# A change to a kernel

A Trainium2 kernel in raw Bass. Each change is traced through the code before it is run; then its result is given, and at the end why.

## The inputs

From the reference program:

~~~python
kernel_name = 'mk_cond_seq_d2_seqx_r8_4e9589'
~~~

The reference program's inputs, by name, type and shape:

~~~text
x: float32 [16, 128, 144]
cond_1152: float32 [16, 144]
L0_cond_w_adaln: float32 [144, 864]
L0_cond_b_adaln: float32 [864]
L0_cond_w_qkv: float32 [144, 432]
L0_cond_b_qkv: float32 [432]
L0_cond_w_proj: float32 [144, 144]
L0_cond_b_proj: float32 [144]
L0_cond_w_gate: float32 [144, 4]
L0_cond_w1: float32 [4, 144, 576]
L0_cond_b1: float32 [4, 576]
L0_cond_w2: float32 [4, 576, 144]
L0_cond_b2: float32 [4, 144]
L1_cond_ln1_w: float32 [144]
L1_cond_ln1_b: float32 [144]
L1_cond_wq: float32 [144, 144]
L1_cond_wk: float32 [144, 144]
L1_cond_wv: float32 [144, 144]
L1_cond_wo: float32 [144, 144]
L1_cond_wo_b: float32 [144]
L1_cond_ln2_w: float32 [144]
L1_cond_ln2_b: float32 [144]
L1_cond_fc1_w: float32 [144, 576]
L1_cond_fc1_b: float32 [576]
L1_cond_fc2_w: float32 [576, 144]
L1_cond_fc2_b: float32 [144]
L1_cond_ada_w: float32 [144, 864]
L1_cond_ada_b: float32 [864]
~~~

## The kernel

This version passes the check below. Parts that the changes do not touch are left out, as marked.

~~~python
from contextlib import ExitStack
import concourse.bass as bass
from concourse import mybir
ALU = mybir.AluOpType
ACT = mybir.ActivationFunctionType
AX = mybir.AxisListType
F32 = mybir.dt.float32
F32R = mybir.dt.float32r
BF16 = mybir.dt.bfloat16
P = 128
BATCH, SEQ, C = 16, 128, 144
HEADS, HD = 16, 9
EXPERTS, HID = 4, 576
SCALE = HD ** -0.5
EPS = (1e-6, 1e-5)
CM = P
CR = C - CM
SLOT = 32
NS = P // SLOT
G = 4
NG = BATCH // G
# ... lines 22 to 28 stand in the diff
MROWS = SROWS + 2
CT = HD * HEADS
ROWS8 = 8 * HEADS
VW = 32
MT0 = EXPERTS * HID // P
MT1 = 5
MSET = (0, 1, 3, 4)
def build(nc, x, cond, w_adaln, b_adaln, w_qkv, b_qkv, w_proj, b_proj, w_gate, w1, b1, w2, b2,
          ln1_w, ln1_b, wq, wk, wv, wo, wo_b, ln2_w, ln2_b, fc1_w, fc1_b, fc2_w, fc2_b,
          ada_w, ada_b, out):
    qk_dram = nc.dram_tensor("qk_scratch", [G, 2, PARTS, CT, SEQ], BF16).ap()
    gate_dram = nc.dram_tensor("gate_scratch", [2, 2, BATCH, C], F32).ap()
    with ExitStack() as ctx:
        def sb(name, shape, dt=F32):
            return ctx.enter_context(nc.sbuf_tensor(name, shape, dt))
        def sem(name):
            return ctx.enter_context(nc.semaphore(name))
        bank = [ctx.enter_context(nc.psum_tensor(f"bank{i}", [P, 512], F32)) for i in range(8)]
        S_BANK, ST_BANK, O_BANK, PREP, SMALL = (0, 1), (2, 3), (4, 5), bank[6], bank[7]
        MOD_BANK = (bank[0][:, 0:P], PREP[:, 0:P])
        GATE_BANK = (bank[4][:, 0:2 * C], PREP[:, P:P + 2 * C])
        START_BANK = (PREP, bank[1], bank[2])
# ... lines 51 to 78 left out
        g_att = sb("g_att", [P, G, C])
        g_mlp = sb("g_mlp", [P, G, C])
# ... lines 81 to 119 left out
        QA = sb("QA", [P, G, HEADS, SEQ], BF16)
        KA = sb("KA", [P, G, HEADS, SEQ], BF16)
        V = sb("V", [P, G, HEADS, VW])
        v_last = sb("v_last", [P, C])
        mx = sb("mx", [P, HEADS])
        mp = sb("mp", [P, 2, HEADS], BF16)
        mT = sb("mT", [2 * HEADS, SEQ], BF16)
# ... lines 127 to 130 left out
        aT = sb("aT", [P, SEQ])
        aTr = sb("aTr", [CR + 1, SEQ])
# ... lines 133 to 135 left out
        lmax = sb("lmax", [P, G])
        beat = sb("beat", [P, EXPERTS, G, EXPERTS])
        cnt = sb("cnt", [P, G, EXPERTS])
        sel = sb("sel", [P, G, EXPERTS])
        dl = sb("dl", [P, G, EXPERTS])
        ex = sb("ex", [P, G, EXPERTS])
        es = sb("es", [P, G, EXPERTS])
        den = sb("den", [P, G])
        rden = sb("rden", [P, G])
        cw = sb("cw", [P, G, EXPERTS])
        bw2 = sb("bw2", [P, 2, C])
        bias2 = sb("bias2", [P, 2, C])
        acc = sb("acc", [P, C])
        names = """ld_x0 ld_x ld_c ld_ada0 ld_ada1 ld_ln ld_qkv0 ld_qkv1 ld_wo ld_w1 ld_f1 ld_w2
            zeroed pooled silu cond_T cond_c mod_mm mod_done gate_c gate_st wsplit qk_weights split_s
# ... lines 151 to 157 stand in the diff
        qk_ld = [sem(f"qk_ld{j}") for j in range(G)]
        def need(eng, name, value):
            if isinstance(value, int) and value <= 0:
                return
            eng.wait_ge(s[name], value)
        def xt(t):
            return xs[:, bass.ds(t * C, C)] if not isinstance(t, int) else xs[:, t * C:(t + 1) * C]
        def col(tile, ph, t):
            return tile[:, ph, t:t + 1] if isinstance(t, int) else tile[:, ph, bass.ds(t, 1)]
        def following(ph, g):
            if isinstance(g, int) and g == NG - 1:
                return (ph + 1, 0) if ph < 3 else None
            return ph, g + 1
        def attention_order(first, last, mod_too=False):
            tail = mlp_prefix(last)
            for pos in range(0 if first else -AHEAD, QUADS * (G + 1) if last else QUADS * G - AHEAD):
                k, q = pos // QUADS, pos % QUADS
                own = k < G
                if pos + LEAD < QUADS * G or (own and not last):
# ... lines 177 to 184 stand in the diff
                    yield "LOAD", (0, 2)
                if pos - 1 < QUADS * G and not (first and pos == 0):
                    yield "PV", pos - 1
                if q == 2 and (k + 1 < G or (own and not last)):
                    yield "MAX_T", k + 1
                if not (first and k < 1) and q > 0:
# ... lines 191 to 216 stand in the diff
        def mlp_prefix(last):
            if not last:
                return None
            return [[("MLP", s_) for s_ in part] for part in
                    (OVERLAP[0:2], OVERLAP[2:3], OVERLAP[3:4], OVERLAP[4:])]
        OVERLAP = [("GATE_LOAD", 0), ("UP", 0), ("UP", 1), ("UP", 2), ("UP", 3), ("NORM", 1), ("NORM_APPLY", 1)]
        def attention_start(L):
            if L == 0:
                for t in range(3):
                    yield "QK", t
                    yield "QK_PARTS", t
                for j in range(G):
                    yield "LOAD", (0, j)
                yield "V", (0, 0)
                yield "V", (0, 1)
            yield "NORM", 1
            yield "NORM_APPLY", 1
            for p in range(LEAD):
                yield "MAX", p
                if p == 2:
                    yield "H_MAIN", 1
                if p == 4:
                    yield "H_REST", 1
# ... lines 240 to 246 stand in the diff
                if not (last and L == 1):
                    yield "NORM", 1
                    yield "NORM_APPLY", 1
            tiles = MT0 if L == 0 else MT1
            for m in range(tiles):
                if L == 0 and m == 4:
                    yield "LOGITS", 0
                if not (first and m < 4):
                    yield "UP", m
                if L == 0 and m == 6:
                    yield "LOGITS_T", 0
                if L == 0 and m == 10:
                    yield "MIX", 0
            if L == 1:
                between = {0: [("H_MAIN", 1)], 1: [("H_REST", 1)], 2: [("H_SPLIT", 1)]}
            else:
                between = {1: [("H_MAIN", 1)], 2: [("H_REST", 1)], 3: [("H_SPLIT", 1)]}
            if last:
                between = {-1: [("H_MAIN", 1)], 0: [("H_REST", 1)], 1: [("H_SPLIT", 1)],
                           2: [("START", ("QK", 0))],
                           3: [("START", ("QK_PARTS", 0)), ("START", ("QK", 1))],
                           4: [("START", ("QK_PARTS", 1)), ("START", ("QK", 2))],
                           5: [("START", ("QK_PARTS", 2)), ("START", ("V", (0, 0)))]
                           + [("START", ("LOAD", (0, j))) for j in range(G)],
                           6: [("START", ("V", (0, 1)))]} if L == 0 else {}
# ... lines 272 to 275 left out
        def phases(eng, setup, attention, mlp):
# ... lines 277 to 285 left out
            for L in range(2):
                for what, i in attention_start(L):
                    attention(what, i, L, 0, True)
                group(attention_order(True, False, mod_too=L == 0), attention, L, 0)
                with eng.Fori(1, NG - 1) as g:
                    group(attention_order(False, False), attention, L, g)
                group(attention_order(False, True), attention, L, NG - 1)
                group(mlp_order(L, True, False), mlp, L, 0)
                with eng.Fori(1, NG - 1) as g:
                    group(mlp_order(L, False, False), mlp, L, g)
                group(mlp_order(L, False, True), mlp, L, NG - 1)
        def after(ph, g):
            return (ph + 1, 0) if isinstance(g, int) and g == NG - 1 else (ph, g + 1)
        def inputs_used(eng, ph, g):
            if isinstance(g, int) and g == 0:
                ph, g = ph - 1, NG
            if ph in (0, 2):
                need(eng, "v_mm", 2 * (NG * (ph // 2) + g))
# ... lines 304 to 314 left out
        def _(sp):
# ... lines 316 to 319 left out
            def load_ada(L, w, b):
                done = s[f"ld_ada{L}"]
                sp.dma_start(ada_m[L], w[0:CM, :]).then_inc(done, 16)
                sp.dma_start(ada_r[L][0:CR, :], w[CM:C, :]).then_inc(done, 16)
                sp.dma_start(ada_r[L][CR:CR + 1, :], b.unsqueeze(0)).then_inc(done, 16)
# ... lines 325 to 344 left out
            def load_late(step):
# ... lines 346 to 366 left out
                if step == 3:
# ... lines 368 to 377 left out
                    sp.dma_start(b2_sb[:, :, :], b2.partition_broadcast(P)).then_inc(s["ld_w2"], 16)
# ... lines 379 to 383 left out
            def wait_loads(a):
                if not isinstance(a, int) or a > 0:
                    sp.wait_ge(qk_ld[G - 1], QK_LOADS * a)
            def store_parts(a, t):
# ... lines 388 to 390 left out
                for which, lo, n, row in (((t - 1, 0, ROWS8, 0),) if t > 0 else
                                          ((0, 0, HEADS, ROWS8), (1, HEADS, HEADS, ROWS8))):
                    for p in range(PARTS):
                        sp.dma_start(qk_dram[:, which, p, row:row + n, :].rearrange("j c t -> c j t"),
                                     parts[lo:lo + n, t, p, :].rearrange("c (j t) -> c j t", j=G)
                                     ).then_inc(s["scr_w"], 16)
            def load_qk(a, j):
                slot_free = 16 * a - 16 + 4 * j + 4
                if not isinstance(a, int):
                    slot_free = sp.snap(slot_free)
                need(sp, "st_mm", slot_free)
                if j == 0:
                    need(sp, "scr_w", 192 * (a + 1))
                sp.dma_start(QA[0:SROWS, j, :, :].rearrange("p h t -> p (h t)"),
                             qk_dram[j, 0].rearrange("s (d h) t -> (s d) (h t)", h=HEADS)
                             .partition_broadcast(PARTS)).then_inc(qk_ld[j], 16)
                for p in range(PARTS):
                    r = p * PARTS * HD
# ... lines 409 to 419 stand in the diff
                             gates[:, L, :].rearrange("b (w c) -> b w c", w=2)).then_inc(s["gate_st"], 16)
                need(sp, "gate_st", 16 * (L + 1))
# ... lines 422 to 430 stand in the diff
                    if i == MOD_STEPS - 1:
                        store_gates(1)
                if L == 0 and what == "H_REST" and isinstance(g, int) and g == NG - 1:
                    load_late(3)
                nxt = a if start else a + 1
                if what == "QK_PARTS":
                    store_parts(nxt, i)
                if what == "LOAD":
                    load_qk(a + i[0], i[1])
# ... lines 440 to 446 stand in the diff
                    ov = out.rearrange("b p c -> p b c")
                    dst = ov[:, t:t + G, :] if isinstance(g, int) else ov[:, bass.ds(t, G), :]
                    src = xs[:, t * C:(t + G) * C] if isinstance(g, int) \
                        else xs[:, bass.ds(t * C, G * C)]
                    sp.dma_start(dst, src.rearrange("p (b c) -> p b c", c=C)).then_inc(s["st_out"], 16)
            phases(sp, lambda: None, attention, mlp)
            sp.wait_ge(s["st_out"], 16 * NG)
        @block.gpsimd
        def _(pool):
            gp = nc.gpsimd
            gp.memset(ident[:, :], 0.0)
            gp.memset(identb[:, :], 0.0)
            gp.memset(xr[:, :, :, :], 0.0)
            gp.memset(minus_half[:, :], -0.5)
            gp.memset(lnr[:, 0:1], 1.0)
# ... lines 462 to 469 left out
            gp.memset(V[:, :, :, :], 0.0).then_inc(s["pooled"], 1)
            pool.wait_ge(s["pooled"], 3)
            gp.memset(V[:, :, :, HD:HD + 1], 1.0)
# ... lines 473 to 479 left out
            def split(n, hi, lo, rest, src, srcr):
                gp.tensor_tensor(lo[:, :], src, hi[:, :].bitcast(F32),
# ... lines 482 to 487 left out
                                     ALU.subtract).then_inc(s["split_s"], 1)
                    pool.wait_ge(s["split_s"], 3 * n + 2 + i)
            def inverse_deviation(ph, g):
                n = NG * ph + g
                need(pool, "aggr_s", n + 1)
                gp.tensor_tensor(rstd[:, :], var_eps[:, :], minus_half[:, :],
                                 ALU.pow).then_inc(s["rstd_s"], 1)
            def part_c(a, t):
                n = rows(t)
                need(pool, "part_b", 3 * a + t + 1)
                gp.tensor_tensor(parts[0:n, t, 2, :], resid[0:n, :], parts[0:n, t, 1, :],
                                 ALU.subtract).then_inc(s["part_c"], 1)
            def attention(what, i, L, g, start=False):
                a = NG * L + g
                if what == "NORM":
# ... lines 503 to 509 stand in the diff
                    else:
                        split(1, wg_hi, wg_lo, wg_r, sg[:, :], sgr[:, :])
                        split(2, f1_hi, f1_lo, f1_r, sf, sfr)
            def mlp(what, i, L, g):
                if what == "NORM":
                    inverse_deviation(*after(2 * L + 1, g))
                if what != "MIX":
                    return
                if isinstance(g, int) and g == 0:
                    pool.wait_ge(s["ld_w2"], NW2)
                for j in range(G):
                    t = G * g + j
                    if j == 0:
                        need(pool, "cw_s", g + 1)
                    wcol = cw[:, j, :].unsqueeze(2).to_broadcast([P, EXPERTS, C])
# ... lines 525 to 541 left out
        def _(act):
            sc = nc.scalar
            def h_main(ph, g):
                n = NG * ph + g
                inputs_used(act, ph, g)
                if isinstance(n, int) and n == 0:
                    act.wait_ge(s["mod_read"], 1)
                need(act, "T_done", 2 * n + 1)
                for j in range(G):
                    t = G * g + j
                    last = sc.activation(h32[:, j * SEQ:(j + 1) * SEQ], PREP[:, j * SEQ:(j + 1) * SEQ],
                                         ACT.Identity, bias=col(b_main, ph, t), scale=col(a_main, ph, t))
                last.then_inc(s["h_main"], 1)
            def h_round(ph, g, rest):
                n = NG * ph + g
                if rest:
                    need(act, "h_rest", n + 1)
                    sc.copy(hR[:, :], r32[:, :]).then_inc(s["r_hi"], 1)
                else:
                    need(act, "h_main", n + 1)
                    sc.copy(hhi[:, :], h32[:, :]).then_inc(s["h_hi"], 1)
            def part_a(a, t, src):
                n = rows(t)
                if t == 0:
                    need(act, "scr_w", 192 * a)
                need(act, "qk_mm", 3 * a + t + 1)
                sc.copy(parts[0:n, t, 0, :], src[0:n, :]).then_inc(s["part_a"], 1)
            def part_b(a, t):
                n = rows(t)
                need(act, "part_r", 3 * a + t + 1)
                sc.copy(parts[0:n, t, 1, :], resid[0:n, :]).then_inc(s["part_b"], 1)
            def v_out(a, k):
                need(act, "v_mm", 2 * a + k + 1)
                if isinstance(a, int) and a == 0 and k == 0:
                    act.wait_ge(s["pooled"], 4)
                if k == 0:
                    need(act, "pv_mm", 16 * (a - 1) + 12)
                    sc.copy(V[:, 0:G - 1, :, 0:HD].rearrange("p j h d -> p (j h) d"),
                            PREP[:, 0:(G - 1) * C].rearrange("p (h d) -> p h d", d=HD)
# ... lines 581 to 587 stand in the diff
                sc.copy(V[:, G - 1, :, 0:HD],
                        v_last[:, :].rearrange("p (h d) -> p h d", d=HD)).then_inc(s["v3_ready"], 1)
            def m_out(B):
                need(act, "mt_mm", B + 1)
                need(act, "m_ld", 16 * B)
                sc.copy(mT[:, :], SMALL[0:2 * HEADS, 0:SEQ // 2].bitcast(BF16)).then_inc(s["mt_c"], 1)
            def m_store(B, j):
                need(act, "mt_c", B + 1)
                act.dma_start(QA[SROWS:MROWS, j, :, :], mT[:, :]).then_inc(s["m_ld"], 16)
            def exp_quad(qi, q):
                need(act, "st_mm", qi + 1)
                need(act, "pv_mm", qi - 1)
                sc.activation(pr[:, q % 2, :], bank[ST_BANK[q % 2]][:, :], ACT.Exp,
                              scale=SCALE).then_inc(s["exp_s"], 1)
            def o_out(B, j):
                need(act, "pv_mm", 4 * B + 4)
                need(act, "o_T", B)
                sc.copy(osb[:, :], bank[O_BANK[j % 2]][:, :]).then_inc(s["o_ev"], 1)
            def a_out(B, o_bank):
                need(act, "a_T", B + 1)
                need(act, "proj_mm", B)
                sc.copy(aT[:, :], o_bank[:, 0:SEQ])
                sc.copy(aTr[:, :], o_bank[0:CR + 1, SEQ:2 * SEQ]).then_inc(s["a_c"], 1)
            def gates_out(L):
                act.wait_ge(s["mod_mm"], 3 * L + 3)
                if L == 1:
                    act.wait_ge(s["mod_read"], 2)
                for w in range(2):
                    sc.copy(gates[:, L, w * C:(w + 1) * C],
                            GATE_BANK[L][0:BATCH, w * C:(w + 1) * C]).then_inc(s["gate_c"], 1)
            def setup():
                act.wait_ge(s["ld_c"], 16)
                sc.activation(c_tmp[:, C:2 * C], c_nat[:, 0:C], ACT.Exp, scale=-1.0).then_inc(s["silu"], 1)
                act.wait_ge(s["cond_T"], 1)
                sc.copy(cT[:, :], SMALL[:, 0:BATCH])
                sc.copy(cTr[:, :], SMALL[0:CR + 1, BATCH:2 * BATCH]).then_inc(s["cond_c"], 1)
            def attention(what, i, L, g, start=False):
                a = NG * L + g
# ... lines 626 to 636 left out
                if what == "V":
                    v_out(a + i[0], i[1])
                if what == "V3":
                    v_take(a)
                if what == "H_MAIN":
                    h_main(*after(2 * L, g))
                if what in ("H_REST", "H_SPLIT"):
                    h_round(*after(2 * L, g), what == "H_SPLIT")
                if what == "QK":
                    part_a(nxt, i, START_BANK[i] if start else PREP)
                if what == "QK_PARTS":
                    part_b(nxt, i)
                if what == "MOD" and i == MOD_STEPS - 1:
                    gates_out(1)
                if L == 0 and isinstance(g, int) and g == NG - 1:
                    if what == "NORM":
                        act.wait_ge(s["ld_w1"], 16 * (2 + 3 * NS))
# ... lines 654 to 660 stand in the diff
                            last = sc.copy(dst, src)
                        last.then_inc(s["wsplit"], 1)
            def mlp(what, i, L, g):
                if what == "LOGITS":
                    need(act, "gl_mm", g + 1)
                    need(act, "lg_T", g)
                    sc.copy(lgT[:, :], SMALL[0:EXPERTS, :]).then_inc(s["gl_c"], 1)
                if what == "UP" and L == 0:
                    if i == 0 and isinstance(g, int) and g == 0:
                        act.wait_ge(s["split_s"], 9)
                    if i == 0:
                        need(act, "w2_mm", 8 * g)
                    need(act, "w1_mm", MT0 * g + i + 1)
                    sc.activation(hid[:, i * GT:(i + 1) * GT], bank[i % 4][:, :],
                                  ACT.Gelu_apprx_tanh).then_inc(s["gelu"], 1)
                if what == "UP" and L == 1:
                    if i == 0:
                        need(act, "w2_mm", 8 * NG)
# ... lines 679 to 681 left out
                    dst = hid[:, i * GT:(i + 1) * GT] if i < 4 else hid4[0:n, :]
                    sc.activation(dst, bank[i % 4][0:n, :], ACT.Gelu).then_inc(s["f1_gelu"], 1)
                if what == "MIX":
                    need(act, "gate_e", g + 1)
                    sc.activation(ex[:, :, :], dl[:, :, :], ACT.Exp).then_inc(s["gate_x"], 1)
                if what == "H_MAIN":
                    h_main(*after(2 * L + 1, g))
                if what in ("H_REST", "H_SPLIT"):
                    h_round(*after(2 * L + 1, g), what == "H_SPLIT")
# ... lines 691 to 698 left out
        def _(dve):
            v = nc.vector
            done = [0]
            def step(ins):
                done[0] += 1
                ins.then_inc(s["mod_done"], 1)
                dve.wait_ge(s["mod_done"], done[0])
            def weights(L):
                dve.wait_ge(s["ld_qkv%d" % L], NQKV[L])
                for src, dst in ((sq[L], wp32), (sqr[L], wr32)):
                    sv = src[:, 0:2 * C].rearrange("p (w h d) -> p w d h", w=2, d=HD)
                    for w in range(2):
                        v.tensor_copy(dst[:, w * ROWS8:(w + 1) * ROWS8].rearrange("p (d h) -> p d h", d=8),
                                      sv[:, w, 0:8, :])
                    last = v.tensor_copy(dst[:, 2 * ROWS8:2 * C].rearrange("p (w h) -> p w h", w=2),
# ... lines 714 to 727 left out
            def modulation(L):
# ... lines 729 to 746 left out
                v.tensor_copy(c_tmp[:, 0:1], c_tmp[:, C:C + 1]).then_inc(s["mod_read"], 1)
            def norm(ph, g):
                n = NG * ph + g
                if ph == 0:
                    if isinstance(g, int) and g == 0:
# ... lines 752 to 754 left out
                elif ph == 2:
                    need(dve, "x_mlp", G * g + G)
                else:
                    need(dve, "x_att", BATCH * (ph // 2) + G * g + G)
# ... lines 759 to 774 left out
            def norm_apply(ph, g):
                n = NG * ph + g
                need(dve, "rstd_s", n + 1)
                need(dve, "T_done", 2 * n)
                if isinstance(n, int) and n == 0:
# ... lines 780 to 788 left out
            def h_rest(ph, g):
                n = NG * ph + g
                need(dve, "T_done", 2 * n + 2)
                inputs_used(dve, ph, g)
                for j in range(G):
                    t = G * g + j
                    last = v.tensor_scalar(r32[:, j * SEQ:(j + 1) * SEQ], PREP[:, j * SEQ:(j + 1) * SEQ],
                                           col(a_rest, ph, t), col(b_rest, ph, t), ALU.mult, ALU.add)
                last.then_inc(s["h_rest"], 1)
            def h_split(ph, g):
                n = NG * ph + g
# ... lines 800 to 802 left out
                half = slice(2 * SLOT, P)
                v.tensor_tensor(hR[half, :], r32[half, :], hR[half, :].bitcast(F32),
                                ALU.subtract).then_inc(s["h_ready"], 1)
            def part_r(a, t, src):
# ... lines 807 to 809 left out
                v.tensor_tensor(resid[0:n, :], src[0:n, :], parts[0:n, t, 0, :],
                                ALU.subtract).then_inc(s["part_r"], 1)
            def row_max(B, q):
# ... lines 813 to 815 left out
                v.tensor_reduce(mx[:, HQ * q:HQ * (q + 1)],
                                bank[S_BANK[q % 2]][:, :].rearrange("p (h k) -> p h k", k=SEQ),
                                AX.X, ALU.max).then_inc(s["max_s"], 1)
            def max_split(B):
                need(dve, "max_s", 4 * B + 4)
                need(dve, "mt_mm", B)
                v.tensor_copy(mp[:, 0, :], mx[:, :]).then_inc(s["msplit"], 1)
                need(dve, "msplit", 2 * B + 1)
                v.tensor_tensor(mp[:, 1, :], mx[:, :], mp[:, 0, :], ALU.subtract).then_inc(s["msplit"], 1)
                need(dve, "msplit", 2 * B + 2)
            def normalise(B, o_bank):
                need(dve, "o_T", B + 1)
                ov = o_bank[:, :].rearrange("p (h w) -> p h w", w=VW)
                v.reciprocal(rinv[:, :], ov[:, :, HD]).then_inc(s["rinv_s"], 1)
                need(dve, "rinv_s", B + 1)
                need(dve, "a_T", B)
                v.tensor_tensor(an[:, 0:C].rearrange("p (h d) -> p h d", d=HD), ov[:, :, 0:HD],
                                rinv[:, :].unsqueeze(2).to_broadcast([P, HEADS, HD]),
                                ALU.mult).then_inc(s["an_s"], 1)
# ... lines 835 to 842 stand in the diff
            def gating(g):
                n = 4 * g
                need(dve, "lg_T", g + 1)
                need(dve, "cw_b", g)
                v.tensor_copy(lg[:, :, :].rearrange("p j e -> p (j e)"),
                              SMALL[:, 0:G * EXPERTS]).then_inc(s["gate_s"], 1)
                need(dve, "gate_s", n + 1)
                v.tensor_reduce(lmax[:, :], lg[:, :, :], AX.X, ALU.max)
                for e in range(EXPERTS):
                    for lo, hi, op in ((0, e, ALU.is_gt), (e + 1, EXPERTS, ALU.is_ge)):
                        if lo < hi:
                            last = v.tensor_tensor(beat[:, e, :, lo:hi],
                                                   lg[:, :, e:e + 1].to_broadcast([P, G, hi - lo]),
                                                   lg[:, :, lo:hi], op)
                last.then_inc(s["gate_s"], 1)
                need(dve, "gate_s", n + 2)
# ... lines 859 to 861 left out
                v.tensor_reduce(cnt[:, :, :], beat[:, :, :, :].rearrange("p b j e -> p j e b"),
                                AX.X, ALU.add).then_inc(s["gate_s"], 1)
                need(dve, "gate_s", n + 3)
                v.tensor_scalar(sel[:, :, :], cnt[:, :, :], 1.5, None, ALU.is_lt).then_inc(s["gate_s"], 1)
                need(dve, "gate_s", n + 4)
            def mixing(g):
                need(dve, "gate_x", g + 1)
                v.tensor_tensor(es[:, :, :], ex[:, :, :], sel[:, :, :], ALU.mult).then_inc(s["cw_b"], 1)
                need(dve, "cw_b", g + 1)
                v.tensor_reduce(den[:, :], es[:, :, :], AX.X, ALU.add).then_inc(s["mix_s"], 1)
                need(dve, "mix_s", 2 * g + 1)
                v.reciprocal(rden[:, :], den[:, :]).then_inc(s["mix_s"], 1)
                need(dve, "mix_s", 2 * g + 2)
# ... lines 875 to 878 left out
            def experts_residual(g, j, pair):
                t = G * g + j
                if j == 0 and pair == 0:
                    need(dve, "cw_s", g + 1)
                    need(dve, "g_mlp_ld", 16 * (g + 1))
                if pair == 0:
                    need(dve, "b2_s", 3 * t + 3)
                for e in (2 * pair, 2 * pair + 1):
# ... lines 887 to 889 left out
                    src = bank[O_BANK[e // 2]][:, (e % 2) * C:(e % 2 + 1) * C]
                    v.scalar_tensor_tensor(acc[:, :], src, cw[:, j, e:e + 1],
# ... lines 892 to 896 left out
                v.tensor_tensor(tmp[:, :], acc[:, :], g_mlp[:, j, :], ALU.mult).then_inc(s["acc_g"], 1)
                need(dve, "acc_g", t + 1)
                v.tensor_tensor(xt(t), xt(t), tmp[:, :], ALU.add).then_inc(s["x_mlp"], 1)
            def mlp_residual(g, j):
                t = G * g + j
                if j == 0:
                    need(dve, "g_mlp_ld", 16 * (NG + g + 1))
                need(dve, *(("x_att", 2 * BATCH) if isinstance(t, int) and t == 0
                            else ("x_mlp", BATCH + t)))
                need(dve, "f2_mm", t + 1)
                v.tensor_tensor(tmp[:, :], bank[O_BANK[j % 2]][:, 0:C], g_mlp[:, j, :],
                                ALU.mult).then_inc(s["f2_t"], 1)
                need(dve, "f2_t", t + 1)
                v.tensor_tensor(xt(t), xt(t), tmp[:, :], ALU.add).then_inc(s["x_mlp"], 1)
# ... lines 911 to 930 left out
            def attention(what, i, L, g, start=False):
                a = NG * L + g
                B = G * a
                if what == "NORM":
# ... lines 935 to 937 left out
                if what == "H_REST":
                    h_rest(*after(2 * L, g))
                if what == "H_SPLIT":
                    h_split(*after(2 * L, g))
                if what == "QK":
                    part_r(a if start else a + 1, i, START_BANK[i] if start else PREP)
# ... lines 944 to 947 left out
                if what == "MOD" and i == MOD_STEPS - 1:
                    modulation(1)
                if L == 0 and what == "H_SPLIT" and isinstance(g, int) and g == NG - 1:
# ... lines 951 to 955 left out
            def mlp(what, i, L, g):
                if what == "NORM":
# ... lines 958 to 960 left out
                if what == "H_REST":
                    h_rest(*after(2 * L + 1, g))
                if what == "H_SPLIT":
# ... lines 964 to 975 left out
        def _(pe):
            te = nc.tensor
            def transposes(ph, g, rest):
                n = NG * ph + g
# ... lines 980 to 984 left out
                for j in range(G):
                    src = xr[:, j, :, :].rearrange("p s c -> p (s c)") if rest else xn[:, j, :]
                    last = te.transpose(PREP[:, j * SEQ:(j + 1) * SEQ], src, ident[:, :])
                last.then_inc(s["T_done"], 1)
            def product(dst, hi, lo, rest, cols):
                te.matmul(dst, lo[:, cols], hhi[:, :], start=True, stop=False)
                te.matmul(dst, hi[:, cols], hlo[:, :], start=False, stop=False)
                te.matmul(dst, rest[:, cols], hR[:, :], start=False, stop=False)
                return te.matmul(dst, hi[:, cols], hhi[:, :], start=False, stop=True)
            def qk(ph, g, a, L, t, dst):
                if t == 0:
                    need(pe, "h_ready", NG * ph + g + 1)
                    need(pe, "qk_weights", L + 1)
                if dst is PREP:
                    need(pe, "part_r", 3 * a + t)
                cols = slice((t - 1) * ROWS8, t * ROWS8) if t > 0 else slice(2 * ROWS8, 2 * C)
                product(dst[0:rows(t), :], wqk_hi[L], wqk_lo[L], wqk_r[L], cols).then_inc(s["qk_mm"], 1)
            def values(a, L, k):
# ... lines 1003 to 1011 stand in the diff
            def scores(a, B, j, q):
                qi = 4 * B + q
                need(pe, "max_s", qi - 1)
                if q == 0:
                    pe.wait_ge(qk_ld[j], QK_LOADS * (a + 1))
                for i in range(HQ):
                    h = HQ * q + i
                    last = te.matmul(bank[S_BANK[q % 2]][:, i * SEQ:(i + 1) * SEQ],
                                     QA[0:SROWS, j, h, :], KA[0:SROWS, j, h, :], start=True, stop=True)
                last.then_inc(s["s_mm"], 1)
            def scores_T(B, j, q):
                need(pe, "exp_s", 4 * B + q - 1)
                if q == 0:
                    need(pe, "m_ld", 16 * (B + 1))
                for i in range(HQ):
                    h = HQ * q + i
                    last = te.matmul(bank[ST_BANK[q % 2]][:, i * SEQ:(i + 1) * SEQ],
                                     KA[0:MROWS, j, h, :], QA[0:MROWS, j, h, :], start=True, stop=True)
                last.then_inc(s["st_mm"], 1)
            def weigh(a, B, j, q):
                need(pe, "exp_s", 4 * B + q + 1)
                if q == 0:
                    need(pe, "att_t", B - 1)
                    need(pe, *(("v3_ready", a + 1) if j == G - 1 else ("v_ready", 2 * a + 1)))
                for i in range(HQ):
                    last = te.matmul(bank[O_BANK[j % 2]][SLOT * i:SLOT * (i + 1), q * SEQ:(q + 1) * SEQ],
                                     V[:, j, HQ * q + i, :], pr[:, q % 2, i * SEQ:(i + 1) * SEQ],
                                     start=True, stop=True)
                last.then_inc(s["pv_mm"], 1)
            def out_T(B, o_bank):
                need(pe, "o_ev", B + 1)
                for q in range(QUADS):
                    last = te.transpose(o_bank[:, q * SEQ:(q + 1) * SEQ], osb[:, q * SEQ:(q + 1) * SEQ],
                                        ident[:, :])
                last.then_inc(s["o_T"], 1)
            def max_T(B):
                need(pe, "msplit", 2 * B + 2)
                need(pe, "mt_c", B)
                te.transpose(SMALL[0:2 * HEADS, 0:SEQ // 2].bitcast(BF16),
                             mp[:, :, :].rearrange("p s h -> p (s h)"), identb[:, :]).then_inc(s["mt_mm"], 1)
            def att_T(B, o_bank):
                need(pe, "an_s", B + 1)
                te.transpose(o_bank[:, 0:SEQ], an[:, 0:CM], ident[:, :])
                te.transpose(o_bank[0:CR + 1, SEQ:2 * SEQ], an[:, CM:C + 1], ident[:, :]).then_inc(s["a_T"], 1)
            def project(L, B, o_bank):
                need(pe, "a_c", B + 1)
                te.matmul(o_bank[:, 0:C], aTr[:, :], wo_r[L][:, :], start=True, stop=False)
                te.matmul(o_bank[:, 0:C], aT[:, :], wo_m[L][:, :], start=False,
                          stop=True).then_inc(s["proj_mm"], 1)
            def modulation(L, steps):
                pe.wait_ge(s[f"ld_ada{L}"], NADA)
                bk = MOD_BANK[L]
                def modulate(dst, lo, n):
                    te.matmul(dst, ada_m[L][:, lo:lo + n], cT[:, :], start=True, stop=False)
                    return te.matmul(dst, ada_r[L][:, lo:lo + n], cTr[:, :], start=False, stop=True)
                for i in steps:
# ... lines 1068 to 1076 left out
                    for w, k in enumerate((2, 5)):
                        dst = GATE_BANK[L][0:BATCH, w * C:(w + 1) * C]
                        te.matmul(dst, cT[:, :], ada_m[L][:, k * C:(k + 1) * C], start=True, stop=False)
                        te.matmul(dst, cTr[:, :], ada_r[L][:, k * C:(k + 1) * C], start=False,
                                  stop=True).then_inc(s["mod_mm"], 1)
            def setup():
                pe.wait_ge(s["pooled"], 2)
                pe.wait_ge(s["silu"], 2)
                te.transpose(SMALL[:, 0:BATCH], c_nat[:, 0:CM], ident[0:BATCH, 0:BATCH])
                te.transpose(SMALL[0:CR + 1, BATCH:2 * BATCH], c_nat[:, CM:C + 1],
                             ident[0:BATCH, 0:BATCH]).then_inc(s["cond_T"], 1)
                pe.wait_ge(s["cond_c"], 1)
                modulation(0, range(4))
                transposes(0, 0, False)
                transposes(0, 0, True)
                modulation(0, (4,))
# ... lines 1093 to 1101 stand in the diff
                    if what == "PV" and i == 0:
                        need(pe, "gate_c", 2)
# ... lines 1104 to 1110 stand in the diff
                if what == "QK":
                    if start:
                        qk(2 * L, g, a, L, i, START_BANK[i])
                    else:
                        qk(2 * L, g + 1, a + 1, L, i, PREP)
                if what == "V":
                    if L == 0 and not start and i == (0, 0):
                        pe.wait_ge(s["mod_read"], 2)
                        pe.wait_ge(s["gate_c"], 4)
                    values(a + i[0], L, i[1])
                if what == "MOD":
                    need(pe, "part_r", 3 * (a + 2))
                    modulation(1, (i,))
                if what == "MAX":
                    scores(a + i // (QUADS * G), B + i // QUADS, i // QUADS % G, i % QUADS)
                if what == "SCORE":
                    scores_T(B + i // QUADS, i // QUADS % G, i % QUADS)
                if what == "PV":
                    weigh(a + i // (QUADS * G), B + i // QUADS, i // QUADS % G, i % QUADS)
# ... lines 1130 to 1135 stand in the diff
                if what == "PROJ":
                    project(L, B + i, bank[O_BANK[i % 2]])
            def up(L, g, m):
                count, done, tiles = ("w1_mm", "gelu", MT0) if L == 0 else ("f1_mm", "f1_gelu", MT1)
                if m == 0:
                    need(pe, "h_ready", NG * (2 * L + 1) + g + 1)
                    need(pe, "split_s", 9)
                    need(pe, "exp_s", 64 * (L + 1))
                    need(pe, "max_s", 64 * (L + 1))
                need(pe, done, tiles * g + (m - 3 if m >= 4 else 0))
                n = P if L == 0 or m < 4 else HID - 4 * P
                hi, lo, rest = (w1_hi, w1_lo, w1_r) if L == 0 else (f1_hi, f1_lo, f1_r)
                last = product(bank[m % 4][0:n, :], hi, lo, rest, slice(m * P, m * P + n))
                last.then_inc(s[count], 1)
            def down_experts(g, j, pair):
                t = G * g + j
                tok = slice(j * SEQ, (j + 1) * SEQ)
# ... lines 1153 to 1155 left out
                for e in (2 * pair, 2 * pair + 1):
                    dst = bank[O_BANK[pair]][:, (e % 2) * C:(e % 2 + 1) * C]
                    for i in range(MT1):
                        at = (e * HID // P + i) * GT + j * SEQ
                        last = te.matmul(dst, hid[:, at:at + SEQ], w2_sb[:, MT1 * e + i, :],
                                         start=(i == 0), stop=(i == MT1 - 1))
                last.then_inc(s["w2_mm"], 1)
            def down(g, j):
# ... lines 1164 to 1167 left out
                dst = bank[O_BANK[j % 2]][:, 0:C]
                for m in range(MT1):
                    n = P if m < 4 else HID - 4 * P + 1
                    src = hid[:, m * GT + j * SEQ:m * GT + (j + 1) * SEQ] if m < 4 \
                        else hid4[0:n, j * SEQ:(j + 1) * SEQ]
                    last = te.matmul(dst, src, f2_sb[0:n, m, :], start=(m == 0), stop=(m == MT1 - 1))
                last.then_inc(s["f2_mm"], 1)
            def mlp(what, i, L, g):
                ph = 2 * L + 1
                if what == "LOGITS":
                    need(pe, "h_ready", NG * ph + g + 1)
                    need(pe, "split_s", 9)
                    need(pe, "mt_c", BATCH)
                    need(pe, "gate_s", 4 * g)
                    product(SMALL[0:EXPERTS, :], wg_hi, wg_lo, wg_r,
                            slice(0, EXPERTS)).then_inc(s["gl_mm"], 1)
                if what == "LOGITS_T":
                    for j in range(G):
                        last = te.transpose(SMALL[:, j * EXPERTS:(j + 1) * EXPERTS],
                                            lgT[:, j * SEQ:(j + 1) * SEQ], ident[0:EXPERTS, 0:EXPERTS])
# ... lines 1188 to 1192 left out
                if what == "DOWN":
                    if isinstance(g, int) and g == 0 and i == 0:
                        pe.wait_ge(s["ld_w2"], NW2)
                        need(pe, "att_t", BATCH * (L + 1))
# ... lines 1197 to 1200 left out
                if what == "H_MAIN":
                    transposes(*after(ph, g), False)
                if what == "H_REST":
# ... lines 1204 to 1211 left out
def kernel(**inputs):
# ... lines 1213 to 1222 left out
    out = nc.dram_tensor("out", (BATCH, SEQ, C), F32, kind="ExternalOutput").ap()
    build(nc, *args, out)
    return run_bass_kernel_spmd(nc, [arrays], core_ids=[0]).results[0]["out"]
~~~

## The check

Each version is built for the chip and then run in the instruction-level simulator with its race detector on. The run must end, and the outputs must be finite and agree with the reference within bounds. A version can fail by a data race, a semaphore race, a deadlock, NaN or inf, wrong values, a read of memory that it has not written, or a refusal by the build. The simulator fills memory that was never written with NaN and refuses most reads of bytes that still belong to an earlier tile. The race detector takes semaphore waits and drains, with what follows from them, as order. Queue order serves between TensorE's matmuls and transposes, except in the row-tile case below; on another engine it does not order a compute instruction's write after an earlier compute instruction's read, whatever the distance. It also counts as data races, when nothing orders them, two engines on one PSUM bank and 32-partition quadrant, reads included; two matmuls from different row tiles of one tiling mode into one bank and quadrant; and two Pool instructions in which different Q7 cores both read or both write the same 16 partitions, the cores being counted from each operand's start partition. A wait on an engine's compute instruction covers its earlier compute instructions. Most reads of SBUF or PSUM bytes last written under another tensor's name are refused, padding included.

## Change 1, to the kernel above

~~~diff
--- before.py
+++ after.py
@@ -22,7 +22,7 @@
 GT = G * SEQ
 QUADS = 4
 HQ = HEADS // QUADS
-AHEAD = 4
+AHEAD = 5
 LEAD = 6
 PARTS = 3
 SROWS = PARTS * PARTS * HD
@@ -151,7 +151,7 @@
             stats_s sums_s vars_s aggr_s rstd_s normed T_done h_main h_hi h_rest r_hi h_ready
             qk_mm part_a part_r part_b part_c scr_w v_mm v_ready v3_ready
             s_mm max_s msplit mt_mm mt_c m_ld st_mm exp_s pv_mm o_ev o_T rinv_s an_s a_T a_c
-            proj_mm att_t x_att g_att_ld g_mlp_ld gate_x cw_b mix_s mod_read
+            proj_mm att_t x_att g_att_ld0 g_att_ld1 g_mlp_ld gate_x cw_b mix_s mod_read
             gl_mm gl_c lg_T gate_s gate_e cw_s b2_s w1_mm gelu w2_mm acc_s acc_g x_mlp
             f1_mm f1_gelu f2_mm f2_t st_out""".split()
         s = {n: sem(n) for n in names}
@@ -177,8 +177,8 @@
                     yield "MAX", pos + LEAD
                 if own:
                     yield "SCORE", pos
-                if not last and pos in (2, 3, 4):
-                    yield "QK_PARTS", pos - 2
+                if not last and pos in (1, 2, 3):
+                    yield "QK_PARTS", pos - 1
                 if not last and pos in (4, 8):
                     yield "LOAD", (1, pos // 4 - 1)
                 if pos == -4:
@@ -191,26 +191,28 @@
                     yield ("OUT_T", "ATT_T", "PROJ")[q - 1], k - 1
                 if q == 2 and (k + 1 < G or (own and not last)):
                     yield "MAX_STORE", k + 1
+                if pos == -5:
+                    yield "NORM", 1
                 if pos == -4:
                     yield "V", (0, 0)
-                    yield "NORM", 1
-                if pos == -3:
                     yield "V", (0, 1)
                     yield "NORM_APPLY", 1
+                if pos == -3:
+                    yield "H_MAIN", 1
                 if pos == -2:
-                    yield "H_MAIN", 1
+                    yield "H_REST", 1
                 if pos == -1:
                     yield "LOAD", (0, 3)
-                    yield "H_REST", 1
+                    yield "GATE_LOAD", 0
+                    yield "H_SPLIT", 1
                 if pos == 0:
                     yield "V3", 0
-                    yield "H_SPLIT", 1
-                if pos == 3:
-                    yield "GATE_LOAD", 0
-                if not last and pos in (1, 2, 3):
-                    yield "QK", pos - 1
-                if mod_too and 7 <= pos < 7 + MOD_STEPS:
-                    yield "MOD", pos - 7
+                if pos == 4:
+                    yield "GATE_LOAD", 1
+                if not last and pos in (0, 1, 2):
+                    yield "QK", pos
+                if mod_too and 5 <= pos < 5 + MOD_STEPS:
+                    yield "MOD", pos - 5
                 if not own:
                     yield from tail[q]
         MOD_STEPS = 5
@@ -240,7 +242,8 @@
                 if p == 3:
                     yield "MAX_T", 0
                     yield "MAX_STORE", 0
-            yield "STARTED", 0
+            yield "H_SPLIT", 1
+            yield "GATE_LOAD", 0
         def mlp_order(L, first, last):
             if not first:
                 yield "GATE_LOAD", 0
@@ -409,11 +412,19 @@
                     sp.dma_start(KA[r:r + PARTS * HD, j, :, :].rearrange("p h t -> p (h t)"),
                                  qk_dram[j, 1, p].rearrange("(d h) t -> d (h t)", h=HEADS)
                                  .partition_broadcast(PARTS)).then_inc(qk_ld[j], 16)
-            def load_gate(L, which, g, dst, name, done, count):
-                need(sp, done, count)
-                src = gate_dram[L, which, bass.ds(G * g, G), :] if not isinstance(g, int) \
-                    else gate_dram[L, which, G * g:G * (g + 1), :]
-                sp.dma_start(dst[:, :, :], src.partition_broadcast(P)).then_inc(s[name], 16)
+            def gate_rows(L, which, g, lo, n):
+                t = G * g + lo
+                return gate_dram[L, which, t:t + n, :] if isinstance(t, int) \
+                    else gate_dram[L, which, bass.ds(t, n), :]
+            def load_gate_att(L, g, part):
+                need(sp, "x_att", G * (NG * L + g) - (1 - part))
+                lo, n = ((0, G - 1), (G - 1, 1))[part]
+                sp.dma_start(g_att[:, lo:lo + n, :],
+                             gate_rows(L, 0, g, lo, n).partition_broadcast(P)).then_inc(s[f"g_att_ld{part}"], 16)
+            def load_gate_mlp(L, g):
+                need(sp, "x_mlp", G * (NG * L + g))
+                sp.dma_start(g_mlp[:, :, :],
+                             gate_rows(L, 1, g, 0, G).partition_broadcast(P)).then_inc(s["g_mlp_ld"], 16)
             def store_gates(L):
                 need(sp, "gate_c", 2 * L + 2)
                 sp.dma_start(gate_dram[L].rearrange("w b c -> b w c"),
@@ -422,9 +433,9 @@
             def attention(what, i, L, g, start=False):
                 a = NG * L + g
                 if what == "GATE_LOAD":
-                    load_gate(L, 0, g, g_att, "g_att_ld", "x_att", G * a)
-                if L == 0 and what == "STARTED":
-                    store_gates(0)
+                    if start and L == 0:
+                        store_gates(0)
+                    load_gate_att(L, g, i)
                 if what == "MOD":
                     if i < 3:
                         load_late(i)
@@ -440,7 +451,7 @@
             def mlp(what, i, L, g):
                 m = NG * L + g
                 if what == "GATE_LOAD":
-                    load_gate(L, 1, g, g_mlp, "g_mlp_ld", "x_mlp", G * m)
+                    load_gate_mlp(L, g)
                 if what == "DOWN" and i == G - 1 and L == 1:
                     need(sp, "x_mlp", G * m + G)
                     t = G * g
@@ -503,7 +514,8 @@
                     inverse_deviation(*after(2 * L, g))
                 if what == "QK_PARTS":
                     part_c(a if start else a + 1, i)
-                if L == 0 and isinstance(g, int) and g == NG - 1 and what in ("H_SPLIT", "GATE_LOAD"):
+                if L == 0 and isinstance(g, int) and g == NG - 1 \
+                        and (what == "H_SPLIT" or what == "GATE_LOAD" and i == 1):
                     pool.wait_ge(s["wsplit"], 2 if what == "H_SPLIT" else 3)
                     if what == "H_SPLIT":
                         split(0, w1_hi, w1_lo, w1_r, s1, s1r)
@@ -581,7 +593,7 @@
                             ).then_inc(s["v_ready"], 1)
                 else:
                     need(act, "v3_ready", a)
-                    sc.copy(v_last[:, :], PREP[:, 0:C]).then_inc(s["v_ready"], 1)
+                    sc.copy(v_last[:, :], SMALL[:, 0:C]).then_inc(s["v_ready"], 1)
             def v_take(a):
                 need(act, "v_ready", 2 * a + 2)
                 need(act, "pv_mm", 16 * a)
@@ -654,7 +666,7 @@
                         sc.copy(w1_hi[:, :], s1).then_inc(s["wsplit"], 1)
                     if what == "H_SPLIT":
                         sc.copy(w1_r[:, :], s1r).then_inc(s["wsplit"], 1)
-                    if what == "GATE_LOAD":
+                    if what == "GATE_LOAD" and i == 1:
                         act.wait_ge(s["ld_f1"], 16 * (1 + 2 * NS))
                         for dst, src in ((wg_hi[:, :], sg[:, :]), (wg_r[:, :], sgr[:, :]),
                                          (f1_hi[:, :], sf), (f1_r[:, :], sfr)):
@@ -835,8 +847,8 @@
                 need(dve, "an_s", B + 1)
             def attention_residual(a, t, B, j, o_bank):
                 need(dve, "proj_mm", B + 1)
-                if j == 0:
-                    need(dve, "g_att_ld", 16 * (a + 1))
+                if j in (0, G - 1):
+                    need(dve, "g_att_ld0" if j == 0 else "g_att_ld1", 16 * (a + 1))
                 v.tensor_tensor(tmp[:, :], o_bank[:, 0:C], g_att[:, j, :], ALU.mult).then_inc(s["att_t"], 1)
                 need(dve, "att_t", B + 1)
                 v.tensor_tensor(xt(t), xt(t), tmp[:, :], ALU.add).then_inc(s["x_att"], 1)
@@ -1003,9 +1015,9 @@
                 if k == 0:
                     need(pe, "part_r", 3 * a + 3)
                 else:
-                    need(pe, "v_ready", 2 * a + 1)
+                    need(pe, "mt_c", G * a)
                 for c, j in enumerate(((0, 1, 2), (3,))[k]):
-                    dst, tok = PREP[:, c * C:(c + 1) * C], slice(j * SEQ, (j + 1) * SEQ)
+                    dst, tok = (PREP, SMALL)[k][:, c * C:(c + 1) * C], slice(j * SEQ, (j + 1) * SEQ)
                     te.matmul(dst, h32[:, tok], sq[L][:, 2 * C:3 * C], start=True, stop=False)
                     last = te.matmul(dst, hR[:, tok], wv_r[L][:, :], start=False, stop=True)
                 last.then_inc(s["v_mm"], 1)
@@ -1093,9 +1105,10 @@
             def attention(what, i, L, g, start=False):
                 a = NG * L + g
                 B = G * a
+                if L == 1 and start and what == "V":
+                    need(pe, "gate_s", 4 * NG)
                 if L == 1 and start and what == "MAX" and i == 0:
                     need(pe, "gelu", MT0 * NG)
-                    need(pe, "gate_s", 4 * NG)
                 if L == 1 and what == "PV" and i == 0 and isinstance(g, int) and g == 0:
                     need(pe, "acc_s", 4 * BATCH)
                 if L == 0 and isinstance(g, int) and g == 0 and not start:
@@ -1104,7 +1117,7 @@
                     if what == "PROJ" and i == 0:
                         need(pe, "ld_wo", 16 * 6)
                 if what == "H_MAIN":
-                    need(pe, "v_ready", 2 * a + 2)
+                    need(pe, "v_ready", 2 * a + 1)
                     transposes(*after(2 * L, g), False)
                 if what == "H_REST":
                     transposes(*after(2 * L, g), True)
@@ -1130,6 +1143,8 @@
                 if what == "OUT_T":
                     out_T(B + i, bank[O_BANK[i % 2]])
                 if what == "MAX_T":
+                    if i == 0:
+                        need(pe, "v_ready", 2 * a + 2)
                     max_T(B + i)
                 if what == "ATT_T":
                     att_T(B + i, bank[O_BANK[i % 2]])
~~~

### Trace

1. The diff, hunk by hunk.
- `AHEAD` goes 4 to 5, so each non-last group's range ends one position earlier and each later group's begins at -5.
- Semaphore `g_att_ld` becomes `g_att_ld0` and `g_att_ld1`.
- `QK_PARTS` moves to pos 1..3.
- `NORM` moves to -5, both `V` to -4, `H_MAIN`/`H_REST`/`H_SPLIT` to -3/-2/-1, `GATE_LOAD` 0 to -1 and 1 to 4, `QK` to 0..2, `MOD` to 5..9.
- `attention_start` ends in `H_SPLIT` and `GATE_LOAD` 0 instead of `STARTED`.
- The gate loader splits: `g_att` slots 0..2 and slot 3, with `load_gate_mlp` apart.
- SP: `store_gates(0)` moves under the starting `GATE_LOAD`.
- Pool and ACT: the weight split keys on `GATE_LOAD` with i == 1.
- ACT: `v_last` is read from `SMALL[:, 0:C]`.
- DVE: slots 0 and 3 wait on their own gate semaphores.
- PE: V's second part writes `SMALL` after `mt_c`; the `gate_s` wait moves to `V`; `H_MAIN` waits `v_ready` 2a+1; `MAX_T` 0 waits `v_ready` 2a+2.

2. Loop seam. A non-last group runs up to pos 10, the next starts at -5, and 10+1-16 = -5, so nothing is skipped or repeated. `MAX`: `attention_start` gives 0..5, pos 0 gives 6, pos 10 gives 16 (next group's 0), and pos -5 gives 1. The last group at pos 10 fails `pos + LEAD < QUADS * G` and is barred by `not last`, so its last MAX is 15 at pos 9. It runs to pos 19, closing SCORE, PV and PROJ.

3. New negative indices. Pos -5 has k=-2, q=3. SCORE -5 gives `B-2`, j=2, q=3. PV -6 gives `a-1`, `B-2`, j=2, q=2. PROJ is `k - 1` = -3, giving `B-3` and bank `O_BANK[-3 % 2]` = `O_BANK[1]`, which is right for an odd j. The token is 4g-3, at least 1 for g≥1. Floor division closes this on PE. The corresponding DVE call is left out.

4. Q/K production for group a+1. `QK` t at pos 0,1,2 precedes `QK_PARTS` t at 1,2,3, and `LOAD` (1,0) follows at 4. The load needs `st_mm` 16a+4; SCORE 3 is at pos 3. `LOAD` (1,1) at 8 needs 16a+8; SCORE 7 is at pos 7. MAX 16 at pos 10 waits `qk_ld[0]`, whose load was issued at pos 4. `LOAD` (0,2) at -4 needs SCORE -5, issued at -5. `LOAD` (0,3) at -1 needs SCORE -1, yielded earlier in that position. No cycle.

5. Could the earlier scratch stores meet older scratch loads? The first store now belongs to pos 1, after `LOAD` (0,3) at -1. `wait_loads` waits on `qk_ld[G - 1]`, but the waits at the top of `store_parts` are left out. On PE, QK 0 now follows MAX 6 instead of MAX 7. Both are j=1, so PE's knowledge of completed loads is the same at t=0; later stores follow on SP.

6. H pipeline. `QK` 0 at pos 0 waits `h_ready` for g+1. In groups 1..3 `H_SPLIT` is at -1; for group 0 it is in `attention_start`, so it runs once per group. `h_main` overwrites `h32` after `inputs_used`, `v_mm` 2(g+1) for L=0. Both V parts are at -4 and `H_MAIN` at -3, so that count is reachable. QK reads of `hhi` precede V on PE and are covered too. `NORM` at -5 for phase 1 needs `x_att` 4, long met in group 3; for phase 3 it needs 20, met in L=1's group 3.

7. `PREP`. V part 0 writes 432 columns after `part_r` 3a+3. `H_MAIN` waits `v_ready` 2a+1, which is ACT's copy of that part. Part 1 no longer uses `PREP`, so the dropped second count loses nothing there. For L=0, `MOD` at 5..9 waits `part_r` 6, which QK 2 at pos 2 leads to. V at group 1's pos -4 waits `mod_read` 2 and `gate_c` 4. Closed.

8. `SMALL` before V part 1. Earlier users are `MAX_T` transposes, read by `m_out` with `mt_c`. At -4 of group a there were 4a of them, the last at pos 10 of the previous group. `need(pe, "mt_c", G * a)` gives 4 for a=1 and 12 for a=3. For a=0 `SMALL` held the condition transposes, and `pe.wait_ge(s["cond_c"], 1)` covers ACT's read. For a=4 the last users include the logits. `gate_s` 16 at the starting `V` covers DVE's read, and `LOGITS_T` precedes the DOWN steps. `mt_c` 16 is also met.

9. `SMALL` after V part 1. ACT reads [128,144] after `v_mm` 2a+2. The next PE writer is `MAX_T` 0 at -2 (or in the start), waiting `v_ready` 2a+2. Later `MAX_T` and `LOGITS` follow on PE, whose order serves. The PSUM page of the Trainium skill says any two engines on one bank and quadrant collide, reads included; these two waits separate PE and ACT both ways. The 144 fp32 columns fit one bank, and each accumulation opens with `start=True` and closes before another write.

10. Can `v_out(a,1)` stall? It needs `v3_ready` a, from `V3` at pos 0 of the previous group. `v_out(a,0)` needs `pv_mm` 16(a-1)+12. The twelfth of those is PV -5, yielded at pos -4 ahead of V. `V3` at pos 0 needs `pv_mm` 16a: PV -1 is yielded before it. Closed.

11. Gate slots 0..2. Load 0 for group a needs `x_att` 4a-1, meaning j=2 of the previous group. That PROJ is -2 at pos -1, ahead of `GATE_LOAD` 0, and the `g_att` read precedes the x add carrying the count. Slot 3's load needs 4a: PROJ -1 is at pos 3 and `GATE_LOAD` 1 at pos 4. Values for a=0 are -1 and 0, so `need` returns. For a=4 they are 15 and 16.

12. Gate readers. j=0 at pos 7 waits `g_att_ld0` 16(a+1), and j=1, 2 follow on DVE. j=3 waits `g_att_ld1` 16(a+1). Question: which `a` reaches the function when PROJ is -1 and the residual belongs to the previous group? With the residual's own group the count is met by a load issued at that group's pos 4. With the current group it would wait for a load that itself needs this residual. The DVE call is left out; `attention_residual(a, t, B, j, o_bank)` takes every index as the residual's own, and no printed line contradicts that. Each semaphore has one DMA in flight, since the next waits on `x_att` past the reader.

13. Gate bytes. `store_gates(0)` waits `gate_c` 2 and then `gate_st` 16 before the first load. L=1's store is at MOD 4, pos 9, far ahead. Destination shapes [128,3,144] and [128,1,144] match the broadcast rows, and register indices go through `bass.ds`. One added semaphore is small against the 256 on the core, of which some are reserved.

14. Weight splits. In L=0's group 3, `NORM` at -5 and `H_SPLIT` at -1 precede `GATE_LOAD` 1 at 4, on ACT and Pool alike. The i==1 test makes the copies run once, so `wsplit` still goes 1, 2, 3. `load_late` waits are left out, though its steps keep their order.

15. Weighing. The riskiest new access is V part 1 in `SMALL`, closed by `need(pe, "mt_c", G * a)` before it and `need(pe, "v_ready", 2 * a + 2)` after it. The remaining doubt is a deadlock over the group index of slot 3's gate wait, whose call is not printed. Nothing printed shows a fault, so the forecast is that the version passes.

Verdict before the run: it passes the check (chance of passing: 77 in 100).

### Result

The version passed the check.

## Why change 1 passed

A near version failed with a semaphore race:

~~~text
SemaphoreRace: DVE (I-2844) waits for semaphore $163 g_att_ld >= 64, which can be met by SP (I-282) (incremented it to 64) and also by SP (I-232) (incremented it to 80): on hardware the wait may pass after either.
~~~

From that version to this one:

~~~diff
--- before.py
+++ after.py
@@ -152,5 +152,5 @@
             qk_mm part_a part_r part_b part_c scr_w v_mm v_ready v3_ready
             s_mm max_s msplit mt_mm mt_c m_ld st_mm exp_s pv_mm o_ev o_T rinv_s an_s a_T a_c
-            proj_mm att_t x_att g_att_ld g_mlp_ld gate_x cw_b mix_s mod_read
+            proj_mm att_t x_att g_att_ld0 g_att_ld1 g_mlp_ld gate_x cw_b mix_s mod_read
             gl_mm gl_c lg_T gate_s gate_e cw_s b2_s w1_mm gelu w2_mm acc_s acc_g x_mlp
             f1_mm f1_gelu f2_mm f2_t st_out""".split()
@@ -421,5 +421,5 @@
                 lo, n = ((0, G - 1), (G - 1, 1))[part]
                 sp.dma_start(g_att[:, lo:lo + n, :],
-                             gate_rows(L, 0, g, lo, n).partition_broadcast(P)).then_inc(s["g_att_ld"], 16)
+                             gate_rows(L, 0, g, lo, n).partition_broadcast(P)).then_inc(s[f"g_att_ld{part}"], 16)
             def load_gate_mlp(L, g):
                 need(sp, "x_mlp", G * (NG * L + g))
@@ -849,5 +849,5 @@
                 need(dve, "proj_mm", B + 1)
                 if j in (0, G - 1):
-                    need(dve, "g_att_ld", 32 * a + (16 if j == 0 else 32))
+                    need(dve, "g_att_ld0" if j == 0 else "g_att_ld1", 16 * (a + 1))
                 v.tensor_tensor(tmp[:, :], o_bank[:, 0:C], g_att[:, j, :], ALU.mult).then_inc(s["att_t"], 1)
                 need(dve, "att_t", B + 1)
~~~

The easiest place to break was the split gate load. For group `a`, part 0 waits `x_att` 4a-1 and part 1 waits 4a. So the next group's part 0 is issued after token j=2, while the current group's part 1 may still be landing for j=3.

The near version put both parts on `g_att_ld`, which climbs 16, 32, 48, 64, 80. In group 1 the j=3 wait is `32 * a + 32` = 64. Group 2's part 0 waits only for `x_att` 7, which j=2 of group 1 supplies. Nothing makes it wait for part 1's completion. The message says so: 64 can be met by I-282, or by I-232 which brings it to 80.

The passing version increments `s[f"g_att_ld{part}"]` and waits `16 * (a + 1)` on the part's own semaphore. The next part 0 needs `x_att` 4(a+1)-1, past the j=0 wait. The next part 1 needs 4(a+1), past the j=3 wait. Each semaphore therefore has one DMA in flight.

The rule comes from the message and from the Trainium skill's DMA page: engines of a DMA finish independently, so two DMAs in flight on one semaphore can fill each other's count. Neither version was run on a chip here.

The trace in hindsight. The forecast was right. Step 12 decided it, with "Each semaphore has one DMA in flight, since the next waits on `x_att` past the reader", resting on step 11's thresholds 4a-1 and 4a. Step 15 ranked `SMALL` as riskiest, whose waits in steps 8 and 9 hold. Step 12's open question, which `a` the left-out DVE call passes, is settled by the result as far as deadlock goes, as are the left-out call in step 3 and the `load_late` waits in step 14. Step 5 left the waits at the top of `store_parts` unseen; the simulator found no race there.

To carry over. When one DMA load is split into parts issued at different points, check whether the next round's first part can be in flight before the reader of this round's last part has waited. If it can, and it is not ordered after this round's last part has landed either, a shared semaphore count is ambiguous, and each part needs its own semaphore or one of those two orders.
